# A change to a kernel

A Trainium2 kernel in raw Bass for eight cores. Each change is traced through the code before it is run; then its result is given, and at the end why.

## The inputs

From the reference program:

~~~python
kernel_name = 'mk_macaron_d1_jaxref_1024_ad44dd'
def setup_inputs(seed: int = 0):
    np.random.seed(seed)
    _w = jnp.asarray
    def _L0_attn_setup():
        import jax, jax.numpy as jnp
        import numpy as np
        EMBED_DIM = 1024
        NUM_HEADS = 16
        D_K = EMBED_DIM // NUM_HEADS
        MAX_LEN = 1024
        BATCH = 4
        SEQ = 1024
        key = jax.random.key(seed)
        ks = jax.random.split(key, 6)
        s = 1.0 / np.sqrt(EMBED_DIM)
        return {'x': jax.random.normal(ks[0], (BATCH, SEQ, EMBED_DIM), jnp.float32), 'Wq': jax.random.normal(ks[1], (EMBED_DIM, EMBED_DIM), jnp.float32) * s, 'bq': jnp.zeros((EMBED_DIM,), jnp.float32), 'Wk': jax.random.normal(ks[2], (EMBED_DIM, EMBED_DIM), jnp.float32) * s, 'bk': jnp.zeros((EMBED_DIM,), jnp.float32), 'Wv': jax.random.normal(ks[3], (EMBED_DIM, EMBED_DIM), jnp.float32) * s, 'bv': jnp.zeros((EMBED_DIM,), jnp.float32), 'Wo': jax.random.normal(ks[4], (EMBED_DIM, EMBED_DIM), jnp.float32) * s, 'bo': jnp.zeros((EMBED_DIM,), jnp.float32), 'rel_table': jax.random.normal(ks[5], (2 * MAX_LEN - 1, D_K), jnp.float32)}
    _L0_attn_in = _L0_attn_setup()
    def _L0_ffn_setup():
        import jax, jax.numpy as jnp
        import numpy as np
        DM = 1024
        NEXPERTS = 32
        EXPERTSETS = 4
        EXPERTSIZE = 32
        BATCH, SEQ = (4, 2048)
        key = jax.random.key(seed)
        k0, k1, k2, k3 = jax.random.split(key, 4)
        scale = 0.02
        x = jax.random.normal(k0, (BATCH, SEQ, DM), jnp.float32)
        controller = jax.random.normal(k1, (DM, NEXPERTS, EXPERTSETS), jnp.float32) * scale
        f1 = jax.random.normal(k2, (DM, NEXPERTS, EXPERTSETS, EXPERTSIZE), jnp.float32) * scale
        bias = jnp.zeros((NEXPERTS, EXPERTSETS, EXPERTSIZE), jnp.float32)
        f2 = jax.random.normal(k3, (NEXPERTS, EXPERTSETS, EXPERTSIZE, DM), jnp.float32) * scale
        return {'x': x, 'controller': controller, 'f1': f1, 'bias': bias, 'f2': f2}
    _L0_ffn_in = _L0_ffn_setup()
    _d = {
        "L0_attn_x": _L0_attn_in["x"],
        "L0_attn_Wq": _L0_attn_in["Wq"],
        "L0_attn_bq": _L0_attn_in["bq"],
        "L0_attn_Wk": _L0_attn_in["Wk"],
        "L0_attn_bk": _L0_attn_in["bk"],
        "L0_attn_Wv": _L0_attn_in["Wv"],
        "L0_attn_bv": _L0_attn_in["bv"],
        "L0_attn_Wo": _L0_attn_in["Wo"],
        "L0_attn_bo": _L0_attn_in["bo"],
        "L0_attn_rel_table": _L0_attn_in["rel_table"],
        "L0_ffn_controller": _L0_ffn_in["controller"],
        "L0_ffn_f1": _L0_ffn_in["f1"],
        "L0_ffn_bias": _L0_ffn_in["bias"],
        "L0_ffn_f2": _L0_ffn_in["f2"],
    }
    _x0 = _d["L0_attn_x"]
    _d["L0_attn_x"] = jax.random.normal(jax.random.fold_in(jax.random.key(seed), 1), (8, 2048, 1024), dtype=_x0.dtype)
    del _x0
    return _d
~~~

## The kernel

This version passes the check below. Parts that the changes do not touch are left out, as marked.

~~~python
import numpy as np
from contextlib import ExitStack
import concourse.bass as bass
import concourse.mybir as mybir
from concourse.bass_utils import run_bass_kernel_spmd
from concourse.ap import AP
F32 = mybir.dt.float32
AF = mybir.ActivationFunctionType
ALU = mybir.AluOpType
AX = mybir.AxisListType
S = 2048
DM = 1024
NPAIR = 8
NT = 16
NES = 128
TG = 32
FF = 32
NG = 64
QW = 2175
SCRW = 52736
DO_FFN1 = True
DO_ATTN = True
DO_FFN2 = True
DBG = ""
class Bld:
    ENGS = ("sync", "gpsimd", "tensor", "vector", "scalar")
    def __init__(self, nc, stack):
        self.nc = nc
        self.stack = stack
        self.th = {e: [] for e in self.ENGS}
        self.sems = {}
        self.cnt = {}
    def sem(self, name):
        self.sems[name] = self.stack.enter_context(self.nc.semaphore(name))
        self.cnt[name] = 0
    def wait(self, eng, semname, val):
        if val is None or val <= 0:
            return
        s = self.sems[semname]
        self.th[eng].append(lambda e, s=s, v=val: e.wait_ge(s, v))
    def op(self, eng, fn, inc=None, n=1):
        if inc is None:
            self.th[eng].append(fn)
            return None
        self.cnt[inc] += n
        s = self.sems[inc]
        self.th[eng].append(lambda e, fn=fn, s=s, n=n: fn(e).then_inc(s, n))
        return self.cnt[inc]
    def dma(self, eng, out, in_, inc):
        return self.op(eng, lambda e, o=out, i=in_: e.dma_start(out=o, in_=i),
                       inc=inc, n=16)
def build_nc():
    nc = bass.Bass("TRN2", target_bir_lowering=False)
    x = nc.dram_tensor("x", [S, DM], F32, kind="ExternalInput").ap()
    wqt = nc.dram_tensor("wqt", [DM, DM], F32, kind="ExternalInput").ap()
    wkt = nc.dram_tensor("wkt", [DM, DM], F32, kind="ExternalInput").ap()
    wvt = nc.dram_tensor("wvt", [DM, DM], F32, kind="ExternalInput").ap()
    wot = nc.dram_tensor("wot", [DM, DM], F32, kind="ExternalInput").ap()
    bqs = nc.dram_tensor("bqs", [128, 8], F32, kind="ExternalInput").ap()
    bks = nc.dram_tensor("bks", [128, 8], F32, kind="ExternalInput").ap()
    bvrep = nc.dram_tensor("bvrep", [128, DM], F32, kind="ExternalInput").ap()
    borep = nc.dram_tensor("borep", [128, DM], F32, kind="ExternalInput").ap()
    gttd = nc.dram_tensor("gttd", [128, 2047], F32, kind="ExternalInput").ap()
    ctrlc = nc.dram_tensor("ctrlc", [128, 1024], F32, kind="ExternalInput").ap()
    f1r = nc.dram_tensor("f1r", [DM, NES * FF], F32, kind="ExternalInput").ap()
    f1b = nc.dram_tensor("f1b", [1, NES * FF], F32, kind="ExternalInput").ap()
    f1brep = nc.dram_tensor("f1brep", [32, NES * FF], F32, kind="ExternalInput").ap()
    f2r = nc.dram_tensor("f2r", [NES * FF, DM], F32, kind="ExternalInput").ap()
    identh = nc.dram_tensor("identh", [128, 128], F32, kind="ExternalInput").ap()
    tie4h = nc.dram_tensor("tie4h", [128, 128], F32, kind="ExternalInput").ap()
    out = nc.dram_tensor("out", [S, DM], F32, kind="ExternalOutput").ap()
    xs1 = nc.dram_tensor("xs1", [S, DM], F32).ap()
    xs2 = nc.dram_tensor("xs2", [S, DM], F32).ap()
    aofm = nc.dram_tensor("aofm", [DM, S], F32).ap()
    qsl = nc.dram_tensor("qsl", [3 * 256, QW], F32).ap()
    zdr = nc.dram_tensor("zdr", [4, 128], F32).ap()
    itb = nc.dram_tensor("itb", [NES * NG, DM], F32).ap()
    hsc = nc.dram_tensor("hsc", [S, DM], F32).ap()
    with ExitStack() as stack:
        SCR = stack.enter_context(nc.sbuf_tensor("SCR", [128, SCRW], F32))
        IDENT = stack.enter_context(nc.sbuf_tensor("IDENT", [128, 128], F32))
        TIE4 = stack.enter_context(nc.sbuf_tensor("TIE4", [128, 128], F32))
        EPS = stack.enter_context(nc.sbuf_tensor("EPS", [128, 1], F32))
        PS = stack.enter_context(nc.psum_tensor("PS", [128, 4096], F32))
        P0 = PS[:, 0:2560]
        P1 = PS[:, 2560:3584]
        P2 = PS[:, 3584:4096]
        b = Bld(nc, stack)
        for s_ in ("ld", "sx", "so", "fla", "flb", "fba", "fbb", "fbc", "fbd",
                   "gm", "qwa", "qwb", "qwc", "gra", "grb", "grc",
                   "iwa", "iwb", "rha", "rhb", "xta", "xtb", "aow",
                   "hw", "hr", "lxa", "lxb", "lxc", "lxd",
                   "rga", "rgb", "rgc", "rgd", "rhc", "rhd",
                   "xsa", "xsb", "wka", "wva", "wqa", "aox", "sp",
                   "zwa", "zwb", "zra", "zrb",
                   "pe", "ac", "ve"):
            b.sem(s_)
        DMA_SEMS = ("ld", "sx", "so", "fla", "flb", "fba", "fbb", "fbc", "fbd",
                    "qwa", "qwb", "qwc",
                    "gra", "grb", "grc", "iwa", "iwb", "rha", "rhb",
                    "xta", "xtb", "aow", "hw", "hr", "lxa", "lxb", "lxc", "lxd",
                    "rga", "rgb", "rgc", "rgd", "rhc", "rhd",
                    "xsa", "xsb", "wka", "wva", "wqa", "aox", "sp",
                    "zwa", "zwb", "zra", "zrb")
        def barrier(eng):
            for s_ in DMA_SEMS + ("gm", "pe", "ac", "ve"):
                b.wait(eng, s_, b.cnt[s_])
        def scr(lo, hi, p0=0, p1=128):
            return SCR[p0:p1, lo:hi]
        GTT = 0
        CT = 4096
        BVR = 5120
        BOR = 6144
        BQ = 7168
        BK = 7176
        STT = 7184
        ONES = 7264
        SMALL = 7280
        XA = 7296
        HBASE = XA + 16384
        TAIL = HBASE + 16384
        assert TAIL + 8448 <= SCRW
        b.dma("sync", SCR[:, CT:CT + 1024], ctrlc[:, :], "ld")
        b.dma("sync", SCR[:, BVR:BVR + 1024], bvrep[:, :], "ld")
        b.dma("sync", SCR[:, BOR:BOR + 1024], borep[:, :], "ld")
        b.dma("sync", SCR[:, BQ:BQ + 8], bqs[:, :], "ld")
        b.dma("sync", SCR[:, BK:BK + 8], bks[:, :], "ld")
        b.dma("sync", IDENT[:, :], identh[:, :], "ld")
        b.dma("sync", TIE4[:, :], tie4h[:, :], "ld")
        consts_ld = b.cnt["ld"]
        b.op("gpsimd", lambda e: e.memset(EPS[:, :], 1e-5), inc="gm", n=1)
        b.op("gpsimd", lambda e: e.memset(scr(ONES, ONES + 64, 0, 1), 1.0),
             inc="gm", n=1)
        consts_gp = b.cnt["gm"]
        def emit_ln(src_hbm, mode):
            barrier("sync")
            LXS = ("lxa", "lxb", "lxc", "lxd")
            lx_ld = []
            for ch in range(4):
                src_ap = AP(src_hbm.tensor, src_hbm.offset + 512 * DM * ch,
                            [[DM, 128], [128 * DM, 4], [1, DM]])
                lx_ld.append(b.dma("sync",
                                   AP(SCR[:, :].tensor, XA + 4096 * ch,
                                      [[SCRW, 128], [DM, 4], [1, DM]]),
                                   src_ap, LXS[ch]))
            vsum = 0
            for ch in range(4):
                b.wait("vector", LXS[ch], lx_ld[ch])
                vsum = b.op("vector",
                            lambda e, ch=ch: e.reduce_sum(
                                scr(STT + 4 * ch, STT + 4 * ch + 4),
                                AP(SCR[:, :].tensor, XA + 4096 * ch,
                                   [[SCRW, 128], [DM, 4], [1, DM]]),
                                axis=AX.X),
# ... lines 155 to 165 left out
            vmean = b.op("vector",
                         lambda e: e.tensor_scalar(
                             scr(STT + 32, STT + 48), scr(STT, STT + 16),
                             1.0 / DM, None, ALU.mult),
                         inc="ve")
            b.wait("vector", "ve", vmean)
            vmsq = b.op("vector",
                        lambda e: e.tensor_tensor(
                            scr(SMALL, SMALL + 16), scr(STT + 32, STT + 48),
                            scr(STT + 32, STT + 48), ALU.mult),
                        inc="ve")
            b.wait("vector", "ac", acs)
            b.wait("vector", "ve", vmsq)
            vvar = b.op("vector",
                        lambda e: e.scalar_tensor_tensor(
                            scr(STT + 48, STT + 64), scr(STT + 16, STT + 32),
                            1.0 / DM, scr(SMALL, SMALL + 16),
                            ALU.mult, ALU.subtract),
                        inc="ve")
            b.wait("scalar", "ve", vvar)
            b.wait("scalar", "gm", consts_gp)
            a1 = b.op("scalar",
                      lambda e: e.activation(scr(SMALL, SMALL + 16),
                                             scr(STT + 48, STT + 64),
                                             AF.Ln, bias=EPS[:, 0:1], scale=1.0),
                      inc="ac")
            b.wait("scalar", "ac", a1)
            a2 = b.op("scalar",
                      lambda e: e.activation(scr(STT + 64, STT + 80),
                                             scr(SMALL, SMALL + 16),
                                             AF.Exp, scale=-0.5),
                      inc="ac")
            b.wait("vector", "ac", a2)
# ... lines 199 to 244 left out
        def emit_ffn(src_hbm, dst_hbm, h_ve):
            PRMP = XA + 0
            HFM = XA + 8192
            STG = XA + 8192
            INT = XA + 9216
            ITS = XA + 9728
# ... lines 251 to 255 left out
            XT = XA + 10240
            DS = HBASE + 8192
# ... lines 258 to 366 left out
            def load_f2(j):
                if j >= len(es_seq):
                    return
                slot = j % 4
                b.wait("sync", "pe", f2_rd[slot])
                f2_ld[slot] = b.dma(
                    "sync", scr(F2S[slot], F2S[slot] + 1024, 0, 32),
                    f2r[32 * es_seq[j]:32 * es_seq[j] + 32, :], F2SEM[slot])
# ... lines 375 to 380 left out
            NPK = len(es0_seq)
# ... lines 382 to 411 left out
            for gh in range(2):
                for grp in range(2):
# ... lines 414 to 537 left out
                    def emit_tail(st):
# ... lines 539 to 560 left out
                        for e4 in range(4):
# ... lines 562 to 596 left out
                            ac_hist[f2_idx] = acv
                            b.wait("gpsimd", "ac", acv)
                            gp_prev_it[its2] = b.dma(
                                "gpsimd",
# ... lines 601 to 620 left out
            b.wait("sync", "ve", b.cnt["ve"])
            b.wait("gpsimd", "pe", b.cnt["pe"])
            b.wait("gpsimd", "ve", b.cnt["ve"])
            b.wait("scalar", "pe", b.cnt["pe"])
            b.wait("scalar", "ve", b.cnt["ve"])
            b.wait("tensor", "ve", b.cnt["ve"])
            RHSS = (RHS2, RHS2 + 4096, DS, DS + 4096)
            RSEM_S = ("rha", "rhb", "rhc", "rhd")
            RSEM_G = ("rga", "rgb", "rgc", "rgd")
            def load_rhs(t):
                slot = t % 4
                lasts = [0, 0]
                for a in range(4):
                    g = 4 * t + a
                    src = AP(itb.tensor, g * DM, [[NG * DM, 128], [1, DM]])
                    eng = "sync" if a % 2 == 0 else "gpsimd"
                    sem = RSEM_S[slot] if a % 2 == 0 else RSEM_G[slot]
                    lasts[a % 2] = b.dma(eng,
                                         SCR[:, RHSS[slot] + 1024 * a:
                                             RHSS[slot] + 1024 * (a + 1)],
                                         src, sem)
                return lasts
            def load_xt(t, slot):
                return b.dma("scalar",
                             SCR[:, XT + 1024 * slot:XT + 1024 * (slot + 1)],
                             src_hbm[128 * t:128 * (t + 1), :],
                             "xsa" if slot == 0 else "xsb")
            pre_rhs = [load_rhs(0), load_rhs(1), load_rhs(2)]
            pre_xt = [load_xt(0, 0)]
# ... lines 650 to 653 left out
            for t in range(NT):
                if t + 3 < NT:
                    if t >= 1:
                        b.wait("sync", "pe", pesc_hist[t - 1])
                        b.wait("gpsimd", "pe", pesc_hist[t - 1])
                    pre_rhs.append(load_rhs(t + 3))
                if t + 1 < NT:
# ... lines 661 to 680 left out
                b.wait("vector", "pe", pesc_hist[t])
                b.wait("vector", "xsa" if t % 2 == 0 else "xsb", pre_xt[t])
                vres_hist[t] = b.op("vector",
                                    lambda e, t=t: e.scalar_tensor_tensor(
                                        SCR[:, XT + 1024 * (t % 2):
                                            XT + 1024 * (t % 2) + 1024],
                                        P1[:, 0:1024], 0.5,
                                        SCR[:, XT + 1024 * (t % 2):
                                            XT + 1024 * (t % 2) + 1024],
                                        ALU.mult, ALU.add),
                                    inc="ve")
                b.wait("sync", "ve", vres_hist[t])
                if t >= 1:
                    b.wait("sync", "so", st_hist[t - 1])
                st_last = b.dma("sync", dst_hbm[128 * t:128 * (t + 1), :],
                                SCR[:, XT + 1024 * (t % 2):
                                    XT + 1024 * (t % 2) + 1024], "so")
                st_hist[t] = st_last
            return st_last
        def emit_attn(src_hbm, dst_hbm, hfm_ve):
            NEG = -3.0e38
            GT, AOT, BO2 = 0, 2048, 0
            PT = (3072, 4096)
            WQ, WK, WV = 6144, 46208, 47232
            SR = (XA, XA + 4096, XA + 8192)
            QT = XA + 12288
            KT = (TAIL + 2048, XA + 14336)
            VT = (TAIL + 4096, TAIL)
            QS = (TAIL + 8192, TAIL + 9472, TAIL + 10752)
            WO = TAIL + 2048
            AOF = HBASE
            XT = SR[2]
            MX, NM, ZZ, BQS = STT, STT + 16, STT + 32, STT + 48
            RZ = (TAIL + 12032, TAIL + 12160)
            NIT = 16 * NPAIR
            BK_Q, BK_C, BK_T, BK_PV, BK_PJ = 0, 1024, 2048, 3072, 3584
            def ap(off, dims, p0=0, np_=128):
                return AP(SCR[:, :].tensor, p0 * SCRW + off, [[SCRW, np_]] + dims)
            def pap(off, dims, p0=0, np_=128):
                return AP(PS[:, :].tensor, PS[:, :].offset + p0 * 4096 + off,
                          [[4096, np_]] + dims)
            def wt(eng, *toks):
                for t in toks:
                    if t is not None:
                        b.wait(eng, t[0], t[1])
            SEM = {"tensor": "pe", "scalar": "ac", "vector": "ve", "gpsimd": "gm"}
            def do(eng, fn, sig=True):
                if not sig:
                    b.op(eng, fn)
                    return None
                return (SEM[eng], b.op(eng, fn, inc=SEM[eng]))
            def dma(eng, out, in_, sem):
                return (sem, b.dma(eng, out, in_, sem))
            def mm(out, lhsT, rhs, start, stop, sig=False, tr=False):
                if tr:
                    return do("tensor", lambda e: e.matmul(
                        out, lhsT, rhs, start=start, stop=stop,
                        is_transpose=True), sig)
                return do("tensor", lambda e: e.matmul(
                    out, lhsT, rhs, start=start, stop=stop), sig)
            before = [(s_, b.cnt[s_]) for s_ in ("pe", "ac", "ve", "gm")]
            wt("tensor", ("ve", hfm_ve))
            wt("scalar", ("ve", hfm_ve), ("pe", b.cnt["pe"]))
            wt("vector", ("pe", b.cnt["pe"]))
            wt("gpsimd", *before)
            wt("sync", *before)
            def load_w(src, off, p, sem):
                return dma("sync", ap(off, [[128, 8], [1, 128]]),
                           AP(src.tensor, 128 * p,
                              [[DM, 128], [128 * DM, 8], [1, 128]]), sem)
            w_k = load_w(wkt, WK, 0, "wka")
            w_v = load_w(wvt, WV, 0, "wva")
            w_q = load_w(wqt, WQ, 0, "wqa")
            gt_ld = dma("sync", ap(GT, [[1, 2047]]), gttd[:, :], "ld")
            wt("vector", ("ld", b.cnt["ld"]))
            bq_tok = do("vector", lambda e: e.tensor_scalar(
                scr(BQS, BQS + 8), scr(BQ, BQ + 8), 0.125, None, ALU.mult))
            wt("scalar", bq_tok)
            state = {"pj": None, "q": [None] * 4, "k": [None, None],
                     "v": [None, None], "wk": w_k, "wv": w_v, "wq": w_q}
            def proj_qk_piece(p, dst, woff, bof, scale, wtok, nb, part):
                if part == 0:
                    wt("tensor", wtok, state["pj"])
                tok = None
                for m in (2 * part, 2 * part + 1):
                    tok = mm(PS[:, BK_PJ:BK_PJ + 512],
                             ap(woff + 128 * m, [[1, 128]]),
                             ap(HBASE + 2048 * m + 512 * nb, [[1, 512]]),
                             m == 0, m == 7, sig=(m == 7))
                if part < 3:
                    return None
                wt("scalar", tok)
                state["pj"] = do("scalar", lambda e: e.activation(
                    ap(dst + 512 * nb, [[1, 512]]), PS[:, BK_PJ:BK_PJ + 512],
                    AF.Identity, bias=scr(bof + p, bof + p + 1), scale=scale))
                return tok
            def proj_v_piece(p, c):
                wt("tensor", state["wv"] if c == 0 else None, state["pj"])
                tok = None
                for m in range(8):
                    tok = mm(PS[:, BK_PJ:BK_PJ + 128],
                             ap(HBASE + 2048 * m + 128 * c, [[1, 128]]),
                             ap(WV + 128 * m, [[1, 128]]),
                             m == 0, m == 7, sig=(m == 7))
                wt("vector", tok)
                state["pj"] = do("vector", lambda e: e.tensor_tensor(
                    ap(VT[p % 2] + 128 * c, [[1, 128]]),
                    PS[:, BK_PJ:BK_PJ + 128],
                    ap(BVR + 128 * p, [[1, 128]]), ALU.add))
                return tok
            def pieces_k(p):
                for nb in range(4):
                    for part in range(4):
                        def piece(nb=nb, part=part):
                            tok = proj_qk_piece(p, KT[p % 2], WK, BK, 1.0,
                                                state["wk"], nb, part)
                            if tok:
                                state["k"][p % 2] = state["pj"]
                            if tok and nb == 3 and p + 1 < NPAIR:
                                wt("sync", tok)
                                state["wk"] = load_w(wkt, WK, p + 1, "wka")
                        yield piece
            def pieces_v(p):
                for c in range(NT):
                    def piece(c=c):
                        tok = proj_v_piece(p, c)
                        state["v"][p % 2] = state["pj"]
                        if c == NT - 1 and p + 1 < NPAIR:
                            wt("sync", tok)
                            state["wv"] = load_w(wvt, WV, p + 1, "wva")
                    yield piece
            def pieces_q(p, nbs):
                for nb in nbs:
                    for part in range(4):
                        def piece(nb=nb, part=part):
                            tok = proj_qk_piece(p, QT, WQ, BQS, 0.125, state["wq"],
                                                nb, part)
                            if tok:
                                state["q"][nb] = state["pj"]
                            if tok and nb == 3 and p + 1 < NPAIR:
                                wt("sync", tok)
                                state["wq"] = load_w(wqt, WQ, p + 1, "wqa")
                        yield piece
            def window(q):
                if q <= 7:
                    return 0, 1151 + 128 * q, 896 - 128 * q
                return 128 * q - 896, 3071 - 128 * q, 0
# ... lines 828 to 848 left out
            QSSEM = ("qwa", "qwb", "qwc")
            def emit_qr(n, ci):
                p, q = n // 16, n % 16
                ch = qr_chunks(q)
                if ci >= len(ch):
                    return
                o, wd, g, special = ch[ci]
                wt("tensor", state["q"][q // 4], qr_free[0], gt_ld)
                tok = None
                for h in range(2):
                    tok = mm(pap(BK_Q + 512 * h, [[1, wd]]),
                             ap(QT + 128 * q, [[1, 128]], 64 * h, 64),
                             ap(GT + g, [[1, wd]], 64 * h, 64),
                             True, True, sig=(h == 1))
                slot = nqs[0] % 3
                nqs[0] += 1
                fill_first = special and q >= 8
                base = QS[slot] + (128 if fill_first else 0)
                wt("scalar", tok, qs_free[slot])
                ev = do("scalar", lambda e: e.activation(
                    ap(base, [[640, 2], [1, wd]]),
                    pap(BK_Q, [[512, 2], [1, wd]]), AF.Copy, scale=1.0))
                if special:
                    col = 0 if fill_first else wd - 1
                    fo = QS[slot] if fill_first else QS[slot] + wd
                    ev = do("scalar", lambda e: e.activation(
                        ap(fo, [[640, 2], [1, 128]]),
                        pap(BK_Q + col, [[512, 2], [0, 128]]),
                        AF.Copy, scale=1.0))
                qr_free[0] = ev
                od, wdd = o, wd
                if special:
                    wdd = wd + 128
                    od = o - 128 if fill_first else o
                wt("sync", ev)
                if n >= 3 and ci == 0:
                    wt("sync", rd_tok[n - 3])
                qs_free[slot] = dma(
                    "sync",
                    AP(qsl.tensor, (n % 3) * 256 * QW + od,
                       [[QW, 128], [128 * QW, 2], [1, wdd]]),
                    ap(QS[slot], [[640, 2], [1, wdd]]), QSSEM[slot])
                wr_tok.setdefault(n, []).append(qs_free[slot])
            def band(q):
                lo = max(0, 128 * (q - 8))
                hi = min(S, 128 * (q + 9))
                return lo, hi
            RDSEM = ("gra", "grb", "grc")
            def emit_rd(n):
                q = n % 16
                lo, hi = band(q)
                wt("gpsimd", *wr_tok[n])
                if n >= 3:
                    wt("gpsimd", t_done[n - 3])
                rd_tok[n] = dma(
                    "gpsimd",
                    ap(SR[n % 3] + lo, [[2048, 2], [1, hi - lo]]),
                    AP(qsl.tensor, (n % 3) * 256 * QW + 127 + lo,
                       [[QW - 1, 128], [128 * QW, 2], [1, hi - lo]]),
                    RDSEM[n % 3])
            c_free = [None, None]
            sc_tok = {}
            def sr(n, off, dims, h=None):
                if h is None:
                    return ap(SR[n % 3] + off, [[2048, 2]] + dims)
                return ap(SR[n % 3] + 2048 * h + off, dims)
            def emit_content(n, step):
                p, q = n // 16, n % 16
                c = 3 - step if q <= 7 else step
                wt("tensor", state["q"][q // 4], state["k"][p % 2], c_free[0])
                for h in range(2):
                    tok = mm(PS[:, BK_C + 512 * h:BK_C + 512 * (h + 1)],
                             ap(QT + 128 * q, [[1, 128]], 64 * h, 64),
                             ap(KT[p % 2] + 512 * c, [[1, 512]], 64 * h, 64),
                             True, True, sig=(h == 1))
                lo, hi = band(q)
                j0, j1 = 512 * c, 512 * (c + 1)
                parts = []
                if j0 < lo:
                    parts.append((j0, min(j1, lo), lo))
                if j1 > hi:
                    parts.append((max(j0, hi), j1, hi - 1))
                if max(j0, lo) < min(j1, hi):
                    parts.append((max(j0, lo), min(j1, hi), None))
                wt("vector", tok, rd_tok[n])
                add = None
                for (a0, a1, cc) in parts:
                    far = sc_tok.get(n)
                    if cc is None and far is not None and a0 <= far[0] < a1:
                        wt("vector", far[1])
                    w = a1 - a0
                    in1 = (sr(n, a0, [[1, w]]) if cc is None
                           else sr(n, cc, [[0, w]]))
                    add = do("vector", lambda e, a0=a0, w=w, in1=in1:
                             e.tensor_tensor(
                                 sr(n, a0, [[1, w]]),
                                 pap(BK_C + a0 - j0, [[512, 2], [1, w]]),
                                 in1, ALU.add))
                    if cc is not None:
                        sc_tok[n] = (cc, add)
                c_free[0] = add
                wt("vector", add)
                return do("vector", lambda e: e.reduce_max(
                    ap(MX + 8 * (n % 2) + step, [[4, 2]]),
                    sr(n, j0, [[1, 512]]), axis=AX.X))
            p_tok = {}
            zr_tok = {}
            zw_tok = {}
            def emit_softmax(n, red):
                wt("vector", red)
                nm = NM + 2 * (n % 2)
                red = do("vector", lambda e: e.tensor_reduce(
                    ap(nm, [[1, 2]]),
                    ap(MX + 8 * (n % 2), [[4, 2], [1, 4]]),
                    axis=AX.X, op=ALU.max, negate=True))
                wt("scalar", red)
                zc = ZZ + 4 * (n % 2)
                for h in range(2):
                    p_tok[(n, h)] = do("scalar", lambda e, h=h: e.activation(
                        sr(n, 0, [[1, 2048]], h), sr(n, 0, [[1, 2048]], h),
                        AF.Exp, bias=scr(nm + h, nm + h + 1), scale=1.0,
                        accum_out=scr(zc + h, zc + h + 1)))
            def emit_recip(n):
                zc = ZZ + 4 * (n % 2)
                wt("vector", p_tok[(n, 1)], zw_tok.get(n - 2))
                r = do("vector", lambda e: e.reciprocal(
                    scr(zc + 2, zc + 4), scr(zc, zc + 2)))
                wt("sync", r, zr_tok.get(n - 2))
                for h in range(2):
                    zw_tok[n] = dma(
                        "sync", AP(zdr.tensor, 256 * (n % 2) + 128 * h,
                                   [[1, 128], [1, 1]]),
                        scr(zc + 2 + h, zc + 3 + h),
                        "zwa" if n % 2 == 0 else "zwb")
                wt("gpsimd", zw_tok[n], ao_done.get(n - 2))
                for h in range(2):
                    zr_tok[n] = dma(
                        "gpsimd", ap(RZ[n % 2], [[1, 128]], 64 * h, 64),
                        AP(zdr.tensor, 256 * (n % 2) + 128 * h,
                           [[0, 64], [1, 128]]),
                        "zra" if n % 2 == 0 else "zrb")
            t_free = [None]
            pt_free = [None, None]
            pt_tok = {}
            def emit_t(n, g):
                wt("tensor", t_free[0])
                tok = None
                for h in range(2):
                    wt("tensor", p_tok[(n, h)])
                    for k in range(4):
                        tok = mm(PS[:, BK_T + 512 * h + 128 * k:
                                    BK_T + 512 * h + 128 * (k + 1)],
                                 sr(n, 512 * g + 128 * k, [[1, 128]], h),
                                 IDENT[:, :], True, True,
                                 sig=(h == 1 and k == 3), tr=True)
                t_done[n] = tok
                slot = g % 2
                eng = "vector" if g % 2 == 0 else "scalar"
                wt(eng, tok, pt_free[slot])
                if eng == "vector":
                    t_free[0] = do("vector", lambda e: e.tensor_copy(
                        ap(PT[slot], [[1, 1024]]), PS[:, BK_T:BK_T + 1024]))
                else:
                    t_free[0] = do("scalar", lambda e: e.activation(
                        ap(PT[slot], [[1, 1024]]), PS[:, BK_T:BK_T + 1024],
                        AF.Copy, scale=1.0))
                pt_tok[(n, g)] = t_free[0]
            pv_free = [None]
            ao_tok = [None, None]
            ao_done = {}
            last_ao = [None]
            def emit_pv(n, g):
                p, q = n // 16, n % 16
                wt("tensor", pt_tok[(n, g)], state["v"][p % 2])
                if g == 0:
                    wt("tensor", pv_free[0])
                tok = None
                for k in range(4):
                    kc = 4 * g + k
                    for h in range(2):
                        tok = mm(pap(BK_PV, [[1, 128]], 64 * h, 64),
                                 ap(VT[p % 2] + 128 * kc + 64 * h, [[1, 64]]),
                                 ap(PT[g % 2] + 512 * h + 128 * k, [[1, 128]]),
                                 kc == 0, kc == 15,
                                 sig=(k == 3 and h == 1))
                pt_free[g % 2] = tok
                if g == 3:
                    slot = (n // 4) % 2
                    wt("vector", tok)
                    wt("vector", zr_tok[n])
                    if q % 4 == 0:
                        wt("vector", ao_tok[slot])
                    pv_free[0] = do("vector", lambda e: e.tensor_tensor(
                        ap(AOT + 512 * slot + 128 * (q % 4), [[1, 128]]),
                        PS[:, BK_PV:BK_PV + 128],
                        ap(RZ[n % 2], [[1, 128]]), ALU.mult))
                    ao_done[n] = pv_free[0]
                    if q % 4 == 3:
                        wt("gpsimd", pv_free[0])
                        ao_tok[slot] = dma(
                            "gpsimd",
                            AP(aofm.tensor, 128 * p * S + 512 * (q // 4),
                               [[S, 128], [1, 512]]),
                            ap(AOT + 512 * slot, [[1, 512]]),
                            "aow" if slot == 0 else "aox")
                        last_ao[0] = ao_tok[slot]
            for piece in [*pieces_k(0), *pieces_q(0, range(4)), *pieces_v(0)]:
                piece()
            for n in (0, 1):
                for ci in range(4):
                    emit_qr(n, ci)
                emit_rd(n)
            queue = []
            for n in range(NIT):
                p, q = n // 16, n % 16
                if q == 0:
                    queue = []
                    if p > 0:
                        queue += pieces_q(p, (3,))
                    if p + 1 < NPAIR:
                        queue += pieces_k(p + 1)
                        queue += pieces_v(p + 1)
                        queue += pieces_q(p + 1, range(3))
                    done = 0
                if n >= 1 and n + 1 < NIT:
                    emit_rd(n + 1)
                for c in range(4):
                    mx = emit_content(n, c)
                    if n + 2 < NIT:
                        emit_qr(n + 2, c)
                    if c == 3:
                        emit_softmax(n, mx)
                    if c == 1 and n >= 1:
                        emit_recip(n - 1)
                    target = max(-(-len(queue) * (4 * q + c + 1) // 64),
                                 min(len(queue), 4 * q + c + 1, 4))
                    while done < target:
                        queue[done]()
                        done += 1
                    if c == 0:
                        if n >= 2:
                            emit_pv(n - 2, 3)
                    elif n >= 1:
                        emit_pv(n - 1, c - 1)
                    if n >= 1:
                        emit_t(n - 1, c)
            emit_pv(NIT - 2, 3)
            emit_recip(NIT - 1)
            for g in range(4):
                emit_t(NIT - 1, g)
                emit_pv(NIT - 1, g)
            wt("sync", ("pe", b.cnt["pe"]), ("ac", b.cnt["ac"]),
               ("ve", b.cnt["ve"]), ao_tok[0], ao_tok[1], *qs_free)
            aof_ld = []
            wo_ld = None
            for m in range(8):
                wo_ld = dma("sync", ap(WO + 1024 * m, [[1, 1024]]),
                            wot[128 * m:128 * (m + 1), :], "sx")
            bo_ld = dma("sync", ap(BO2, [[1, 1024]]), borep[:, :], "ld")
            aof_ld = None
            for m in range(8):
                aof_ld = dma("sync", ap(AOF + 2048 * m, [[1, 2048]]),
                             aofm[128 * m:128 * (m + 1), :], "lxa")
            xt_ld = [None] * NT
            st_tok = [None] * NT
            XSEM = ("xta", "xtb")
            SSEM = ("so", "sp")
            for t in range(2):
                xt_ld[t] = dma("sync", ap(XT + 1024 * t, [[1, 1024]]),
                               src_hbm[128 * t:128 * (t + 1), :], XSEM[t])
            o_free = [None, None]
            wt("tensor", wo_ld, aof_ld, ("ve", b.cnt["ve"]), ("ac", b.cnt["ac"]))
            wt("vector", bo_ld)
            for t in range(NT):
                ob = 1024 * (t % 2)
                wt("tensor", o_free[t % 2])
                tok = None
                for nb in range(2):
                    for m in range(8):
                        tok = mm(PS[:, ob + 512 * nb:ob + 512 * (nb + 1)],
                                 ap(AOF + 2048 * m + 128 * t, [[1, 128]]),
                                 ap(WO + 1024 * m + 512 * nb, [[1, 512]]),
                                 m == 0, m == 7, sig=(nb == 1 and m == 7))
                xo = XT + 1024 * (t % 2)
                wt("vector", tok, xt_ld[t])
                o_free[t % 2] = do("vector", lambda e, xo=xo, ob=ob: e.tensor_tensor(
                    ap(xo, [[1, 1024]]), PS[:, ob:ob + 1024],
                    ap(xo, [[1, 1024]]), ALU.add))
                wt("vector", o_free[t % 2])
                y = do("vector", lambda e, xo=xo: e.tensor_tensor(
                    ap(xo, [[1, 1024]]), ap(xo, [[1, 1024]]),
                    ap(BO2, [[1, 1024]]), ALU.add))
# ... lines 1141 to 1149 left out
            c_ld = dma("sync", SCR[:, CT:CT + 1024], ctrlc[:, :], "ld")
            for eng in ("vector", "tensor"):
                wt(eng, c_ld)
            return st_tok[NT - 1]
        for eng in ("vector", "scalar", "tensor", "gpsimd"):
            b.wait(eng, "ld", consts_ld)
        cur = x
        if DBG in ("ln", "lnfm"):
            hv = emit_ln(x, "tok" if DBG == "ln" else "fm")
            barrier("sync")
            for t in range(NT):
# ... lines 1161 to 1163 left out
            b.wait("sync", "so", b.cnt["so"])
            emit_block_end = True
        else:
            emit_block_end = False
        if not emit_block_end and DO_FFN1:
            hv = emit_ln(x, "tok")
            emit_ffn(x, xs1, hv)
            cur = xs1
        if not emit_block_end and DO_ATTN:
            hv = emit_ln(cur, "fm")
            emit_attn(cur, xs2 if DO_FFN2 else out, hv)
            cur = xs2 if DO_FFN2 else None
        if not emit_block_end and DO_FFN2:
            hv = emit_ln(cur if cur is not None else x, "tok")
            emit_ffn(cur, out, hv)
        if (not emit_block_end and DBG == "" and DO_FFN1
                and not DO_ATTN and not DO_FFN2):
            barrier("sync")
            for t in range(NT):
# ... lines 1183 to 1188 left out
        b.wait("sync", "so", b.cnt["so"])
        b.wait("sync", "sp", b.cnt["sp"])
        with nc.Block() as block:
            @block.sync
            def _(sync):
                for f in b.th["sync"]:
                    f(sync)
            @block.gpsimd
            def _(gpsimd):
                for f in b.th["gpsimd"]:
                    f(gpsimd)
            @block.tensor
            def _(tensor):
                for f in b.th["tensor"]:
                    f(tensor)
            @block.vector
            def _(vector):
                for f in b.th["vector"]:
                    f(vector)
            @block.scalar
            def _(scalar):
                for f in b.th["scalar"]:
                    f(scalar)
    return nc
def _host_prep(inputs):
# ... lines 1214 to 1233 left out
    g["tie4h"] = np.broadcast_to(np.tile(tie, 4), (128, 128))
# ... lines 1235 to 1237 left out
def kernel(**inputs):
    xfull = np.ascontiguousarray(np.asarray(inputs["L0_attn_x"], dtype=np.float32))
    shards = [np.ascontiguousarray(xfull[i]) for i in range(8)]
    shared = _host_prep(inputs)
    nc = build_nc()
    in_maps = [dict(shared, x=shards[i]) for i in range(8)]
    res = run_bass_kernel_spmd(nc, in_maps, core_ids=list(range(8)))
    outs = [np.asarray(r["out"]) for r in res.results]
    return np.stack(outs, axis=0).astype(np.float32)
~~~

## The check

Each version is built for the chip and then run in the instruction-level simulator with its race detector on. The run must end, and the outputs must be finite and agree with the reference within bounds. A version can fail by a data race, a semaphore race, a deadlock, NaN or inf, wrong values, a read of memory that it has not written, or a refusal by the build. The simulator fills memory that was never written with NaN and refuses most reads of bytes that still belong to an earlier tile.

## Change 1, to the kernel above

~~~diff
--- before.py
+++ after.py
@@ -73,7 +73,6 @@
     xs2 = nc.dram_tensor("xs2", [S, DM], F32).ap()
     aofm = nc.dram_tensor("aofm", [DM, S], F32).ap()
     qsl = nc.dram_tensor("qsl", [3 * 256, QW], F32).ap()
-    zdr = nc.dram_tensor("zdr", [4, 128], F32).ap()
     itb = nc.dram_tensor("itb", [NES * NG, DM], F32).ap()
     hsc = nc.dram_tensor("hsc", [S, DM], F32).ap()
     with ExitStack() as stack:
@@ -92,7 +91,6 @@
                    "hw", "hr", "lxa", "lxb", "lxc", "lxd",
                    "rga", "rgb", "rgc", "rgd", "rhc", "rhd",
                    "xsa", "xsb", "wka", "wva", "wqa", "aox", "sp",
-                   "zwa", "zwb", "zra", "zrb",
                    "pe", "ac", "ve"):
             b.sem(s_)
         DMA_SEMS = ("ld", "sx", "so", "fla", "flb", "fba", "fbb", "fbc", "fbd",
@@ -100,8 +98,7 @@
                     "gra", "grb", "grc", "iwa", "iwb", "rha", "rhb",
                     "xta", "xtb", "aow", "hw", "hr", "lxa", "lxb", "lxc", "lxd",
                     "rga", "rgb", "rgc", "rgd", "rhc", "rhd",
-                    "xsa", "xsb", "wka", "wva", "wqa", "aox", "sp",
-                    "zwa", "zwb", "zra", "zrb")
+                    "xsa", "xsb", "wka", "wva", "wqa", "aox", "sp")
         def barrier(eng):
             for s_ in DMA_SEMS + ("gm", "pe", "ac", "ve"):
                 b.wait(eng, s_, b.cnt[s_])
@@ -711,7 +708,7 @@
             AOF = HBASE
             XT = SR[2]
             MX, NM, ZZ, BQS = STT, STT + 16, STT + 32, STT + 48
-            RZ = (TAIL + 12032, TAIL + 12160)
+            RZ, RB = TAIL + 12032, TAIL + 12160
             NIT = 16 * NPAIR
             BK_Q, BK_C, BK_T, BK_PV, BK_PJ = 0, 1024, 2048, 3072, 3584
             def ap(off, dims, p0=0, np_=128):
@@ -952,8 +949,9 @@
                     ap(MX + 8 * (n % 2) + step, [[4, 2]]),
                     sr(n, j0, [[1, 512]]), axis=AX.X))
             p_tok = {}
-            zr_tok = {}
-            zw_tok = {}
+            z_tok = {}
+            rz_tok = [None]
+            pv_free = [None]
             def emit_softmax(n, red):
                 wt("vector", red)
                 nm = NM + 2 * (n % 2)
@@ -970,23 +968,17 @@
                         accum_out=scr(zc + h, zc + h + 1)))
             def emit_recip(n):
                 zc = ZZ + 4 * (n % 2)
-                wt("vector", p_tok[(n, 1)], zw_tok.get(n - 2))
-                r = do("vector", lambda e: e.reciprocal(
-                    scr(zc + 2, zc + 4), scr(zc, zc + 2)))
-                wt("sync", r, zr_tok.get(n - 2))
-                for h in range(2):
-                    zw_tok[n] = dma(
-                        "sync", AP(zdr.tensor, 256 * (n % 2) + 128 * h,
-                                   [[1, 128], [1, 1]]),
-                        scr(zc + 2 + h, zc + 3 + h),
-                        "zwa" if n % 2 == 0 else "zwb")
-                wt("gpsimd", zw_tok[n], ao_done.get(n - 2))
-                for h in range(2):
-                    zr_tok[n] = dma(
-                        "gpsimd", ap(RZ[n % 2], [[1, 128]], 64 * h, 64),
-                        AP(zdr.tensor, 256 * (n % 2) + 128 * h,
-                           [[0, 64], [1, 128]]),
-                        "zra" if n % 2 == 0 else "zrb")
+                wt("vector", p_tok[(n, 1)])
+                z_tok[n] = do("vector", lambda e: e.reciprocal(
+                    ap(RB, [[64, 2], [1, 64]]), ap(zc, [[1, 2], [0, 64]])))
+            def emit_rz(n):
+                wt("tensor", z_tok[n], pv_free[0], rz_tok[0])
+                tok = mm(PS[:, BK_PV + 128:BK_PV + 256], ap(RB, [[1, 128]]),
+                         IDENT[:, :], True, True, sig=True, tr=True)
+                wt("scalar", tok, pv_free[0])
+                rz_tok[0] = do("scalar", lambda e: e.activation(
+                    ap(RZ, [[1, 128]]), PS[:, BK_PV + 128:BK_PV + 256],
+                    AF.Copy, scale=1.0))
             t_free = [None]
             pt_free = [None, None]
             pt_tok = {}
@@ -1003,7 +995,7 @@
                                  sig=(h == 1 and k == 3), tr=True)
                 t_done[n] = tok
                 slot = g % 2
-                eng = "vector" if g % 2 == 0 else "scalar"
+                eng = "vector" if g in (0, 3) else "scalar"
                 wt(eng, tok, pt_free[slot])
                 if eng == "vector":
                     t_free[0] = do("vector", lambda e: e.tensor_copy(
@@ -1013,15 +1005,13 @@
                         ap(PT[slot], [[1, 1024]]), PS[:, BK_T:BK_T + 1024],
                         AF.Copy, scale=1.0))
                 pt_tok[(n, g)] = t_free[0]
-            pv_free = [None]
             ao_tok = [None, None]
-            ao_done = {}
             last_ao = [None]
             def emit_pv(n, g):
                 p, q = n // 16, n % 16
                 wt("tensor", pt_tok[(n, g)], state["v"][p % 2])
                 if g == 0:
-                    wt("tensor", pv_free[0])
+                    wt("tensor", rz_tok[0])
                 tok = None
                 for k in range(4):
                     kc = 4 * g + k
@@ -1035,14 +1025,13 @@
                 if g == 3:
                     slot = (n // 4) % 2
                     wt("vector", tok)
-                    wt("vector", zr_tok[n])
+                    wt("vector", rz_tok[0])
                     if q % 4 == 0:
                         wt("vector", ao_tok[slot])
                     pv_free[0] = do("vector", lambda e: e.tensor_tensor(
                         ap(AOT + 512 * slot + 128 * (q % 4), [[1, 128]]),
                         PS[:, BK_PV:BK_PV + 128],
-                        ap(RZ[n % 2], [[1, 128]]), ALU.mult))
-                    ao_done[n] = pv_free[0]
+                        ap(RZ, [[1, 128]]), ALU.mult))
                     if q % 4 == 3:
                         wt("gpsimd", pv_free[0])
                         ao_tok[slot] = dma(
@@ -1078,7 +1067,7 @@
                         emit_qr(n + 2, c)
                     if c == 3:
                         emit_softmax(n, mx)
-                    if c == 1 and n >= 1:
+                    if c == 0 and n >= 1:
                         emit_recip(n - 1)
                     target = max(-(-len(queue) * (4 * q + c + 1) // 64),
                                  min(len(queue), 4 * q + c + 1, 4))
@@ -1092,8 +1081,11 @@
                         emit_pv(n - 1, c - 1)
                     if n >= 1:
                         emit_t(n - 1, c)
+                        if c == 0:
+                            emit_rz(n - 1)
             emit_pv(NIT - 2, 3)
             emit_recip(NIT - 1)
+            emit_rz(NIT - 1)
             for g in range(4):
                 emit_t(NIT - 1, g)
                 emit_pv(NIT - 1, g)
~~~

### Trace

1. The hunks, in order.
 - `zdr`, the DRAM scratch of 4x128, goes.
 - Semaphores `zwa`, `zwb`, `zra`, `zrb` leave both lists.
 - `RZ` becomes one buffer at TAIL+12032. `RB` is new at TAIL+12160.
 - `z_tok`, `rz_tok` and an earlier `pv_free` replace `zr_tok` and `zw_tok`.
 - `emit_recip` writes RB on the vector engine. `emit_rz` transposes RB into PSUM columns 3200..3327 and copies them to RZ on scalar.
 - `emit_t` puts g=3 on vector and g=2 on scalar.
 - `emit_pv` at g=0 waits on `rz_tok[0]`. At g=3 vector waits on `rz_tok[0]`, and `ao_done` goes.
 - `emit_recip(n-1)` moves from c=1 to c=0, and `emit_rz(n-1)` follows `emit_t(n-1, 0)`. The tail gains `emit_rz(NIT-1)`.

2. Names and space. Outside the two lists the removed semaphores were named only in the old `emit_recip`, and every printed `zr_tok`, `zw_tok` and `ao_done` use goes with it. TAIL = 7296+32768 = 40064, so RZ = 52096..52223 and RB = 52224..52351, below 52736. These are the bytes of the old RZ pair. QS ends at TAIL+10752+1280 = TAIL+12032, exactly where RZ starts, so there is no overlap.

3. Are the values right? `ap(zc, [[1, 2], [0, 64]])` reads z_h 64 times for each h, and the output `[[64, 2], [1, 64]]` gives RB[q, 64h+j] = 1/z_h[q]. Both shapes are [128, 2, 64] fp32 in SBUF, and only a source repeats. The transpose gives column q, partition 64h+j = 1/z_h[q]. PV writes head h on partitions 64h..64h+63 with queries along the columns. Hence `ap(RZ, [[1, 128]])` matches the product elementwise, as the replicated DMA did. The transpose uses data as lhsT, IDENT as rhs and fp32 output, the same form as `emit_t`.

4. Accumulation bits. Columns 3072..3583 are one bank, number 6, so PV (3072..3199) and the new transpose (3200..3327) share it. The transpose has start=True. The Trainium skill's PSUM page says that this clears the bits of the whole 2 KiB bank in the written quadrants, so an open PV group would lose its partial sum. Is one open? Trip n, c=0 emits `emit_pv(n-2, 3)`, which closes the group with kc=15; then `emit_t(n-1,0)`, then `emit_rz(n-1)`. At c=1 `emit_pv(n-1, 0)` opens the next with kc==0. Trip 1 has no PV before `emit_rz(0)`. The tail closes NIT-2 first, then emits rz, then opens NIT-1. The transpose always sits between groups.

5. Bank 6 collisions. In trip n, tensor waits `pv_free[0]`, the vector read of PV(n-2), before the transpose. Scalar waits the transpose's `pe` token and `pv_free[0]` before its read. The next tensor write to this bank is `emit_pv(n-1, 0)`, which waits `rz_tok[0]`, the scalar copy. The vector read at g=3 waits both the PV token and `rz_tok[0]`. Dropping the old g=0 wait on `pv_free[0]` loses nothing: `emit_rz` has already put that wait on tensor's queue earlier. At trip 1 `pv_free` is None. Bank 6 was then last used by the preceding phases: LN's last vector token is waited through `hfm_ve` on tensor, and LN itself follows a barrier on sync that covers the FFN. The projections use bank 7.

6. Is single RZ safe? rz(n-1) is written in trip n and read by `emit_pv(n-1,3)` in trip n+1, c=0. The next write, rz(n), comes after that call in the same c=0 and scalar waits `pv_free[0]`, which is precisely that read. When `emit_pv(n-2,3)` runs in trip n, `rz_tok[0]` still names rz(n-2), since rz(n-1) comes later. In the tail, `emit_pv(NIT-2,3)` likewise precedes `emit_rz(NIT-1)`.

7. Is single RB safe? `emit_recip(n)` in trip n+1, c=0 waits only `p_tok[(n, 1)]` explicitly, while rz(n-1)'s transpose read RB in trip n. The vector queue, however, has meanwhile passed `wt("vector", tok, rd_tok[n])` in `emit_content(n, 1)`, whose `pe` count is higher than the transpose's, because that content matmul is emitted after `emit_rz(n-1)`. The tensor engine page states that matmuls complete in program order, so that count covers the transpose. In the tail, recip(127) follows content(127,1..3) after rz(126), again covered. The wait orders the two RB writes too.

8. ZZ. Softmax n+2 writes zc through accum_out. It waits `red`, a later `ve` count than recip(n), which was emitted in trip n+1. Recip(n) itself waits `p_tok[(n, 1)]`, the second head's Exp; scalar increments `ac` per head in order, so head 0 is included. Columns zc+2 and zc+3 are no longer read by anyone.

9. `emit_t` engines. PT slot 0 is written by vector at g=0 and scalar at g=2; slot 1 by scalar at g=1 and vector at g=3. Each writer waits `pt_free[slot]`, the PV read, which had waited the previous writer's `pt_tok`. In trip n, c=2, slot 0's `pt_free` is PV(n-1,0) from c=1; for c=0 it is PV(n-2,2) from the trip before. c=3 uses slot 1 after PV(n-1,1) at c=2. Banks 4 and 5 are guarded by `t_free[0]` before the next transposes, whichever engine read. Scalar at g=1 and g=2 in succession meets that same wait.

10. Waits lost with the removed DMAs. Sync lost the waits on `r` and `zr_tok`; gpsimd lost those on `zw_tok` and `ao_done`. Sync's remaining DMAs: QS stores wait `ev` and, for n>=3 at ci 0, `rd_tok[n-3]`; weight loads wait the last matmul's token. Gpsimd's `emit_rd` waits `wr_tok` and `t_done[n-3]`, and transposes wait Exp, hence all earlier SR accesses. The `aow`/`aox` stores keep `pv_free[0]`, and AOT reuse keeps `ao_tok[slot]`. The end-of-attention sync wait names pe, ac, ve, both ao tokens and qs_free; no DMA is left on RZ. qr_chunks is not printed and is untouched.

11. Deadlock. Every wait takes a token already emitted: rz waits z_tok from the same c=0, PV g=0 waits rz from c=0, vector at c=0 waits Exp of the previous trip. The per-engine queues follow one emission order, so no cycle can form.

12. Early bytes. RB and RZ are written in trip 1, before their first reads. Nothing in the earlier phases owned these bytes: the FFN's buffers end at TAIL+8192.

13. Weighing: no fault was found. The riskiest access is the vector overwrite of RB without an explicit wait on the transpose; the `pe` wait in `emit_content` closes it. Next is the shared bank 6, closed by `wt("tensor", rz_tok[0])` and the placement between groups. The forecast is that the version passes.

Verdict before the run: it passes the check (chance of passing: 91 in 100).

### Result

The version passed the check. It also gave the right result on a Trainium2 chip.

## Why change 1 passed

A near version was refused by the build:

~~~text
AssertionError: matmul: the stationary operand (lhsT) lowers to [[52736, 128], [1, 2], [0, 64]], which must be a [K, M] pattern with exactly one free dimension (got 3 dims including the partition dim); slice or rearrange lhsT so its free dims merge (the compiler back end: "RHS AP can only have one free dimension")
  line 1191, in build_nc: @block.tensor
  line 1194, in _: f(tensor)
  line 47, in <lambda>: self.th[eng].append(lambda e, fn=fn, s=s, n=n: fn(e).then_inc(s, n))
  line 733, in <lambda>: return do("tensor", lambda e: e.matmul(
~~~

From that version to this one:

~~~diff
--- before.py
+++ after.py
@@ -709,5 +709,5 @@
             XT = SR[2]
             MX, NM, ZZ, BQS = STT, STT + 16, STT + 32, STT + 48
-            RZ = TAIL + 12032
+            RZ, RB = TAIL + 12032, TAIL + 12160
             NIT = 16 * NPAIR
             BK_Q, BK_C, BK_T, BK_PV, BK_PJ = 0, 1024, 2048, 3072, 3584
@@ -971,11 +971,9 @@
                 wt("vector", p_tok[(n, 1)])
                 z_tok[n] = do("vector", lambda e: e.reciprocal(
-                    scr(zc + 2, zc + 4), scr(zc, zc + 2)))
+                    ap(RB, [[64, 2], [1, 64]]), ap(zc, [[1, 2], [0, 64]])))
             def emit_rz(n):
-                zc = ZZ + 4 * (n % 2)
                 wt("tensor", z_tok[n], pv_free[0], rz_tok[0])
-                tok = mm(PS[:, BK_PV + 128:BK_PV + 256],
-                         ap(zc + 2, [[1, 2], [0, 64]]), IDENT[:, :],
-                         True, True, sig=True, tr=True)
+                tok = mm(PS[:, BK_PV + 128:BK_PV + 256], ap(RB, [[1, 128]]),
+                         IDENT[:, :], True, True, sig=True, tr=True)
                 wt("scalar", tok, pv_free[0])
                 rz_tok[0] = do("scalar", lambda e: e.activation(
@@ -1014,5 +1012,5 @@
                 wt("tensor", pt_tok[(n, g)], state["v"][p % 2])
                 if g == 0:
-                    emit_rz(n)
+                    wt("tensor", rz_tok[0])
                 tok = None
                 for k in range(4):
@@ -1084,6 +1082,9 @@
                     if n >= 1:
                         emit_t(n - 1, c)
+                        if c == 0:
+                            emit_rz(n - 1)
             emit_pv(NIT - 2, 3)
             emit_recip(NIT - 1)
+            emit_rz(NIT - 1)
             for g in range(4):
                 emit_t(NIT - 1, g)
~~~

The place where the build could most easily have refused this version is the stationary operand of the new transpose in `emit_rz`. It is `ap(RB, [[1, 128]])`: one free dimension of 128 elements.

The near version passed `ap(zc + 2, [[1, 2], [0, 64]])` there, using the matmul itself to repeat each reciprocal 64 times. Its message prints exactly that pattern, `[[52736, 128], [1, 2], [0, 64]]`, and asks for "exactly one free dimension". Steps 1 and 0 cannot merge. The rule that decides comes from the message.

In this version the repetition moves to the vector engine. `e.reciprocal` reads `ap(zc, [[1, 2], [0, 64]])` and writes 128 real columns at RB, and this build accepted that pattern on a vector operand. The moved `emit_rz` calls are not what the message names, and how the near version would run with a legal operand is not run.

RB is a single buffer. The vector's wait on the matmul token in `emit_content(n, 1)`, `wt("vector", tok, rd_tok[n])`, comes after the transpose of n-1 on the same `pe` count, so it holds the next reciprocal back. Bank 6 stays sound because the transpose with start=True is issued between PV groups.

The trace in hindsight. Step 3 decided the operand form: "the same form as `emit_t`" is true, since both stationary operands have one free dimension of 128. It did not state that limit, which is what the near version broke.

Step 8 overreaches with "no longer read by anyone": `emit_ln` reads `scr(STT + 32, STT + 48)`, which contains columns zc+2 and zc+3. Inside attention it holds, and LN's read does no harm, because `vmean` writes those columns before LN reads them.

The recounts hold: RZ at 52096, RB ending at 52351, bank 6 as columns 3072 to 3583. Step 5 leans on `emit_ln`, partly left out. The pass settles the doubts on RB reuse, the shared bank and the dropped waits for this build and simulator; the chip result was also right.

To carry over. When a change builds a broadcast for a matmul or transpose, check that the lowered stationary operand has exactly one free dimension, and if not, see whether a vector instruction writes the repeated columns out first. For a single buffer that replaces a pair, find the later wait that covers the old reader.
